# A change to a kernel

A Trainium2 kernel in raw Bass. Each change is traced through the code before it is run; then its result is given, and at the end why.

## The kernel

This version passes the check below. Parts that the changes do not touch are left out, as marked.

~~~python
from contextlib import ExitStack
import concourse.bass as bass
from concourse import mybir
F32 = mybir.dt.float32
F32R = mybir.dt.float32r
BF16 = mybir.dt.bfloat16
I32 = mybir.dt.int32
ALU = mybir.AluOpType
ACT = mybir.ActivationFunctionType
X = mybir.AxisListType.X
ds = bass.ds
P = 128
EPS = 1e-5
def perceiver_kernel(nc, x, ctx_in, Wq, Wkv, Wo, ln1_w, ln1_b, ln2_w, ln2_b,
                     norm_w, norm_b, W_in, conv_w, conv_b, x_proj_w, dt_w, dt_b, A_log, D_skip, W_out,
                     combine_w, top_idx, W1, b1, W2, b2, out):
    B, L, C = x.shape
    S = ctx_in.shape[1]
# ... lines 19 to 21 left out
    CK = C // P
    SJ = S // P
    T = B * L
    TT = T // P
    BP = P // L
    DI = conv_w.shape[0]
    DT = DI // P
    TAPS = conv_w.shape[1]
    NS = A_log.shape[1]
# ... lines 31 to 38 stand in the diff
    assert HP == MISC and C == 2 * P and P == 2 * L and SJ == 8 and TT * P == T == 512
    top = ExitStack()
    with top:
        def sem(name):
            return top.enter_context(nc.semaphore(name))
        def sb(stack, name, shape, dt=F32):
            return stack.enter_context(nc.sbuf_tensor(name, shape, dt))
        def row(v):
            return v.rearrange("(a d) -> a d", a=1)
        ident = sb(top, "ident", [P, P])
        x1 = sb(top, "x1", [P, TT, C])
        q_t = sb(top, "q_t", [P, HP, T])
        psum = top.enter_context(nc.psum_tensor("psum", [P, 8, 512], F32))
# ... lines 52 to 105 left out
        mam = ExitStack()
        room = q_t[:].rearrange("p h t -> p (h t)")
        used = [0]
        def part(*shape):
            size = 1
            for n in shape:
                size *= n
            view = room[:, used[0]:used[0] + size]
            used[0] += size
            return view.rearrange("p (a b) -> p a b", b=shape[-1])
        win = part(CK, 2 * DI)
        wout = part(DT, C)
        wxp = part(DT, NX)
        convw = part(DT, TAPS)
# ... lines 120 to 142 stand in the diff
        trstd = sb(mam, "trstd", [P, TT])
# ... lines 144 to 184 stand in the diff
            "s_id", "s_pstat", "s_pln", "s_platt", "s_pevac", "s_pq", "s_pqe", "s_pwk", "s_pwke", "s_plo"))
        s_cst, s_cmv, s_cvar, s_crs, s_cnm, s_csh, s_cz, s_cw, s_cn, s_khi, s_klo, s_qcur = (sem(n) for n in (
            "s_cst", "s_cmv", "s_cvar", "s_crs", "s_cnm", "s_csh", "s_cz", "s_cw", "s_cn", "s_khi", "s_klo",
            "s_qcur"))
        s_misc, s_mhi, s_mlo = sem("s_misc"), sem("s_mhi"), sem("s_mlo")
        s_latl, s_latm = sem("s_latl"), sem("s_latm")
        (s_lg, s_mx, s_nb, s_exp, s_expl, s_tA, s_tB, s_tC, s_hA, s_hB, s_hC, s_lA, s_lB, s_lC,
         s_den, s_rd, s_pv, s_y, s_yt, s_yte, s_o, s_oe) = (sem(n) for n in (
             "s_lg", "s_mx", "s_nb", "s_exp", "s_expl", "s_tA", "s_tB", "s_tC", "s_hA", "s_hB", "s_hC",
             "s_lA", "s_lB", "s_lC", "s_den", "s_rd", "s_pv", "s_y", "s_yt", "s_yte", "s_o", "s_oe"))
        s_wo, s_woe = sem("s_wo"), sem("s_woe")
        (m_stat, m_ln, m_xt, m_xte, m_xz, m_xze, m_zz, m_conv, m_xc, m_dbc, m_dhi, m_dlo, m_dt0, m_dtu, m_dta,
         m_dtx, m_sel, m_aneg, m_b, m_bs, m_c, m_dec, m_z0, m_drv, m_scan, m_rd, m_acc, m_y, m_out) = (
# ... lines 198 to 206 stand in the diff
            if hp >= n:
                return b, slot, hp - n
            if isinstance(b, int) and b == 0:
                return None
            return b - 1, 1 - slot, hp - n + HP
        def apart(eng):
            eng.sem_inc(s_apart, 1)
        def misc_count(b, m):
            return MISC * b + m + 1
        def misc_dst(slot, m, hi):
# ... lines 217 to 220 left out
            return (kvt_hi if hi else kvt_lo)[slot][:, k, h * 512:(h + 1) * 512]
        def misc_src(m):
            return MB.rearrange("p (a l) -> p a l", l=L) if m < 4 else MB
        def all_steps(loops, body, drain):
            body(0, 0, True, None)
            with loops.Fori(0, B // 2 - 1) as p:
                body(2 * p + 1, 1, True, None)
# ... lines 228 to 233 stand in the diff
            sp.dma_start(x_lat[:], x.rearrange("b l c -> l b c")).then_inc(ld_xlat, 16)
            sp.dma_start(ctx_nat[:], ctx_in[0].rearrange("(p j) c -> p j c", j=SJ)).then_inc(ld_ctx, 16)
            for i, v in enumerate((ln2_w, ln2_b)):
                sp.dma_start(ln2wb[:, i, :], row(v).to_broadcast((L, C))).then_inc(ld_vec2, 16)
            wkv = Wkv.rearrange("(k p) n -> p k n", p=P)
            sp.dma_start(wk_nat[:], wkv[:, :, 0:INNER]).then_inc(ld_wk, 16)
            for i, v in enumerate((ln1_w, ln1_b)):
                sp.dma_start(ln1wb[:, i, :], row(v).to_broadcast((P, C))).then_inc(ld_vec, 16)
            sp.dma_start(wq_sb[:], Wq.rearrange("(k p) n -> p k n", p=P)).then_inc(ld_wq, 16)
            sp.dma_start(wv[:], wkv[:, :, INNER:2 * INNER]).then_inc(ld_wvo, 16)
            sp.dma_start(wo[:], Wo.rearrange("(h p) n -> p h n", p=P)).then_inc(ld_wvo, 16)
            sp.dma_start(x1[:], x.rearrange("(t b) l c -> (b l) t c", b=BP)).then_inc(ld_wvo, 16)
            with sp.Fori(1, B) as b:
                sp.wait_ge(s_misc, MISC * b)
                sp.wait_ge(s_klo, b)
                sp.dma_start(ctx_nat[:], ctx_in[ds(b, 1)].rearrange("a (p j) c -> p (a j) c", j=SJ))\
                    .then_inc(ld_ctx, 16)
            sp.wait_ge(s_qcur, B)
            sp.dma_start(win[:], W_in.rearrange("(k p) n -> p k n", p=P)).then_inc(ld_mam, 16)
            sp.dma_start(wout[:], W_out.rearrange("(k p) n -> p k n", p=P)).then_inc(ld_mam, 16)
            sp.dma_start(wxp[:], x_proj_w.rearrange("(k p) n -> p k n", p=P)).then_inc(ld_mam, 16)
            sp.dma_start(convw[:], conv_w.rearrange("(k p) n -> p k n", p=P)).then_inc(ld_mam, 16)
            with nc.allow_non_contiguous_dma(reason="four short vectors"):
                for i, v in enumerate((conv_b, dt_w, dt_b, D_skip)):
                    sp.dma_start(dvec[:, i, :], v.rearrange("(k p) -> p k", p=P)).then_inc(ld_mam, 16)
# ... lines 259 to 281 stand in the diff
            done = [0]
            def link(ins):
                done[0] += 1
                ins.then_inc(s_pool, 1)
                pool.wait_ge(s_pool, done[0])
            link(pool.memset(ident[:], 0.0))
            pool.affine_select(out=ident[:], in_=ident[:], compare_op=ALU.not_equal, fill=1.0, base=0,
                               pattern=[[-1, P]], channel_multiplier=1).then_inc(s_id, 1)
# ... lines 290 to 300 left out
            def context(b, slot):
# ... lines 302 to 314 left out
                shape = (P, SJ // 2, C)
# ... lines 316 to 331 left out
            pool.tensor_tensor(lat_lo[:], x_lat[:], lat_hi[:].bitcast(F32), ALU.subtract).then_inc(s_plat, 1)
# ... lines 333 to 338 left out
            pool.wait_ge(s_woe, B // 2)
            link(pool.memset(thalf[:], -0.5))
            link(pool.memset(xpad[:], 0.0))
            pool.tensor_scalar(ident_r[:], ident[0:NX, 0:NX], 1.0, 0.0, ALU.mult, ALU.add).then_inc(m_sel, 1)
            pool.wait_ge(m_stat, 1)
            pool.tensor_scalar(tvar[:], tmv[:, :, 1], 1.0, EPS, ALU.mult, ALU.add)
# ... lines 345 to 365 stand in the diff
        @block.vector
        def _(dve):
            done = [0]
            def link(ins):
                done[0] += 1
                ins.then_inc(s_dve, 1)
                dve.wait_ge(s_dve, done[0])
# ... lines 373 to 472 left out
            def drain(b, slot, pair):
                step(b, slot, 0, False, False, pair)
                for hp in (1, 2, 3):
                    p3 = back(b, slot, hp, 3)
                    if p3[0] is not b:
                        dve.wait_ge(s_yt, count(p3[0], p3[2]))
                        dve.tensor_copy(y_t[:], OC[:, 0:C].rearrange("p (k m) -> p k m", k=CK)).then_inc(s_yte, 1)
                    if hp == 3:
                        dve.wait_ge(s_wo, pair + 1)
                        dve.tensor_tensor(x1[:, ds(pair, 1), :], x1[:, ds(pair, 1), :], MB[:, 0:C].unsqueeze(1),
# ... lines 483 to 490 stand in the diff
                    last = dve.tensor_scalar(dst[:, t, :], x1[:, t, :], tmv[:, t, 0:1], rstd[:, t:t + 1],
                                             ALU.subtract, ALU.mult)
            link(last)
            dve.wait_ge(ld_mam, 16 * 11)
            link(dve.tensor_tensor(xn[:], xn[:], nwb[:, 0:1, :].to_broadcast((P, TT, C)), ALU.mult))
            dve.tensor_tensor(xn[:], xn[:], nwb[:, 1:2, :].to_broadcast((P, TT, C)), ALU.add).then_inc(m_ln, 1)
            dve.wait_ge(m_xt, 1)
            link(dve.tensor_copy(xn_t[:], LG))
            dve.sem_inc(m_xte, 1)
            for d in range(DT):
                dve.wait_ge(m_xze, d + 1)
                o = conv[:, d, :].rearrange("p (b l) -> p b l", l=L)
                link(dve.tensor_scalar(o, xpad[:, d, :, 0:L], convw[:, d, 0:1], dvec[:, 0, d:d + 1],
                                       ALU.mult, ALU.add))
                for k in range(1, TAPS):
                    ins = dve.scalar_tensor_tensor(out=o, in0=xpad[:, d, :, k:k + L], scalar=convw[:, d, k:k + 1],
                                                   in1=o, op0=ALU.mult, op1=ALU.add)
# ... lines 508 to 519 stand in the diff
            dve.tensor_tensor(dtx[:], dts[:], xc[:], ALU.mult).then_inc(m_dtx, 1)
            for n in range(NS):
                i = n % 2
                dve.wait_ge(m_z0, n + 1)
                dve.wait_ge(m_drv, n + 1)
                flat = "p a b -> p (a b)"
                dve.tensor_tensor_scan(state[i][:].rearrange(flat), dec[i][:].rearrange(flat),
                                       drive[i][:].rearrange(flat), 0.0, ALU.mult, ALU.add).then_inc(m_scan, 1)
                dve.wait_ge(m_scan, n + 1)
# ... lines 529 to 533 left out
            dve.wait_ge(m_acc, NS)
# ... lines 535 to 537 left out
            dve.tensor_tensor(conv[:], conv[:], zs[:], ALU.mult).then_inc(m_y, 1)
            for t in range(TT):
                dve.wait_ge(m_y, 2 + t)
                link(dve.tensor_tensor(mres[:, t, :], mres[:, t, :], psum[:, 4 + t, 0:C], ALU.add))
                dve.tensor_tensor(x1[:, t, :], x1[:, t, :], mres[:, t, :], ALU.add).then_inc(m_out, 1)
            dve.wait_ge(m_out, TT)
            stats(x1, fstat, fmv, TT).then_inc(f_stat, 1)
            dve.wait_ge(f_rs, 1)
# ... lines 546 to 587 stand in the diff
                act.wait_ge(s_pwk, g + 1)
                act.activation(wk_t[:, 2 * g:2 * g + 2, :], TP[g % 2].rearrange("p (a c) -> p a c", c=C), ACT.Copy)\
                    .then_inc(s_pwke, 1)
            act.wait_ge(s_pevac, 1)
            act.activation(latt_hi[:], LG, ACT.Copy).then_inc(s_pevac, 1)
            for t in range(HP):
                act.wait_ge(s_pq, t + 1)
                act.activation(q_t[:, t, :], psum[:, 4 + t % 2, :], ACT.Copy).then_inc(s_pqe, 1)
            act.wait_ge(s_pqe, HP)
            act.activation(q_cur[:], q_t[:, :, 0:L], ACT.Copy).then_inc(s_qcur, 1)
# ... lines 598 to 602 left out
            def tail_hi(part, now):
                b, slot, hp = now
                u = hp % 2
                turned, high, where, t0, t1 = {"A": (s_tA, s_hA, TP[0], 0, 4), "B": (s_tB, s_hB, TP[1], 4, 8),
# ... lines 607 to 612 left out
            def mean_value(now):
# ... lines 614 to 616 left out
                before = back(b, slot, hp, 1)
# ... lines 618 to 626 left out
            def step(b, slot, hp, live, more, pair):
# ... lines 628 to 635 left out
                if live:
                    act.wait_ge(s_nb, count(b, hp))
                    act.activation(prob[:], LG.rearrange("p a n -> p (a n)"), ACT.Exp,
                                   bias=nbias[slot][:, hp:hp + 1], scale=SCALE,
# ... lines 640 to 642 left out
                    act.activation(prob_lat[hp % 2][:], LAT[:, hp * L:(hp + 1) * L], ACT.Exp,
                                   bias=nbias[slot][:, hp:hp + 1], scale=SCALE,
# ... lines 645 to 661 left out
            act.wait_ge(ld_mam, 16 * 11)
            act.activation(a_neg[:], a_neg[:], ACT.Exp).then_inc(m_aneg, 1)
            act.wait_ge(m_aneg, 1)
            act.activation(a_neg[:], a_neg[:], ACT.Copy, scale=-1.0).then_inc(m_aneg, 1)
            act.wait_ge(m_ln, 1)
            for t in range(2 * DT):
                act.wait_ge(m_xz, t + 1)
                if t < DT:
                    act.activation(xpad[:, t, :, TAPS - 1:], psum[:, t % 2, :].rearrange("p (b l) -> p b l", l=L),
# ... lines 671 to 676 stand in the diff
            act.wait_ge(m_dbc, 1)
            act.activation(dbc_hi[:], psum[0:NX, 2, :], ACT.Copy).then_inc(m_dhi, 1)
            for d in range(DT):
                act.wait_ge(m_dtu, d + 1)
                act.activation(read[0][:, d, :], state[0][:, d, :], ACT.Abs).then_inc(s_act, 1)
            for d in range(DT):
                act.wait_ge(s_act, d + 1)
                act.activation(read[0][:, d, :], read[0][:, d, :], ACT.Exp, scale=-1.0).then_inc(s_act, 1)
            for d in range(DT):
                act.wait_ge(s_act, DT + d + 1)
                act.activation(read[1][:, d, :], read[0][:, d, :], ACT.Ln, bias=1.0).then_inc(m_dta, 1)
            act.wait_ge(m_dtx, 1)
            for n in range(NS):
# ... lines 690 to 693 left out
                act.activation(bmat[i][:], psum[:, 4 + 3 * i, :], ACT.Copy).then_inc(m_bs, 1)
                if n >= 2:
                    act.wait_ge(m_scan, n - 1)
# ... lines 697 to 710 stand in the diff
            pe.wait_ge(ld_wk, 16)
            for g in range(HP // 2):
                if g >= 2:
                    pe.wait_ge(s_pwke, g - 1)
                for a in range(2):
                    for k in range(CK):
                        last = pe.transpose(TP[g % 2][:, (2 * a + k) * P:(2 * a + k + 1) * P],
                                            wk_nat[:, k, (2 * g + a) * P:(2 * g + a + 1) * P], ident[:])
# ... lines 719 to 778 left out
            def turn(now, part):
# ... lines 780 to 786 left out
                before = back(b, slot, hp, 1)
# ... lines 788 to 794 left out
            def times_rows(now):
# ... lines 796 to 799 left out
                before = back(b, slot, hp, 1)
# ... lines 801 to 811 left out
            def turn_value(now):
                b, slot, hp = now
                pe.wait_ge(s_y, count(b, hp))
                before = back(b, slot, hp, 1)
# ... lines 816 to 876 left out
            for k in range(CK):
                for t in range(TT):
                    last = pe.transpose(psum[:, k, t * P:(t + 1) * P], xn[:, t, k * P:(k + 1) * P], ident[:])
            last.then_inc(m_xt, 1)
            pe.wait_ge(m_xte, 1)
            for t in range(2 * DT):
                if t >= 2:
                    pe.wait_ge(m_xze, t - 1)
                for k in range(CK):
# ... lines 886 to 895 stand in the diff
                same = ident_r[:, r:r + 1].to_broadcast((NX, P))
                pe.matmul(where, same, dbc_hi[:], start=True, stop=False)
                return pe.matmul(where, same, dbc_lo[:], start=False, stop=True)
            spread(psum[:, 3, :], 0).then_inc(m_dt0, 1)
            pe.wait_ge(m_xze, 2 * DT)
            pe.wait_ge(m_dtx, 1)
            def spread_in(n):
                if n >= 2:
                    pe.wait_ge(m_bs, n - 1)
                spread(psum[:, 4 + 3 * (n % 2), :], 1 + n).then_inc(m_b, 1)
            def spread_out(n):
# ... lines 907 to 912 stand in the diff
            for n in range(NS):
                if n + 2 < NS:
                    spread_in(n + 2)
                pe.wait_ge(m_rd, n + 1)
                for d in range(DT):
                    last = pe.matmul(psum[:, d, :], ident[:], read[n % 2][:, d, :], start=(n == 0),
                                     stop=(n == NS - 1))
# ... lines 920 to 979 stand in the diff
        'L0_attn_W_out', 'L0_ffn_combine_weights', 'L0_ffn_top_idx', 'L0_ffn_W1', 'L0_ffn_b1', 'L0_ffn_W2',
        'L0_ffn_b2']
_OUTS = [((8, 64, 256), 'float32')]
def kernel(**inputs):
# ... lines 984 to 989 left out
    for name in _INS:
        a = _np.ascontiguousarray(inputs[name])
        arrays[f"in_{name}_dram"] = a
        args.append(nc.dram_tensor(f"in_{name}_dram", a.shape, _mybir.dt.from_np(a.dtype), kind="ExternalInput").ap())
    for i, (shape, dtype) in enumerate(_OUTS):
        dt = _mybir.dt.from_np(_np.dtype(dtype))
        args.append(nc.dram_tensor(f"out_{i}_dram", shape, dt, kind="ExternalOutput").ap())
# ... lines 997 to 1000 left out
~~~

## The check

Each version is built for the chip and then run in the instruction-level simulator with its race detector on. The run must end, and the outputs must be finite and agree with the reference within bounds. A version can fail by a data race, a semaphore race, a deadlock, NaN or inf, wrong values, a read of memory that it has not written, or a refusal by the build. The simulator fills memory that was never written with NaN and refuses most reads of bytes that still belong to an earlier tile.

## Change 1, to the kernel above

~~~diff
--- before.py
+++ after.py
@@ -31,8 +31,10 @@
     NX = x_proj_w.shape[1]
     E, _, FF = W1.shape
     FT = FF // P
-    SLOTS = top_idx.shape[0]
-    SC = SLOTS // P
+    SC = top_idx.shape[0] // P
+    RING = 4
+    EG = E // RING
+    ROUNDS = T // P
     SCALE = float(DH) ** -0.5
     GT = 4
     MISC = 8
@@ -120,23 +122,32 @@
         dvec = part(4, DT)
         a_neg = part(DT, NS)
         nwb = part(2, C)
+        idx_rows = part(3, SC * E)
+        pick = sb(mam, "pick", [P, TT, E, P], F32R)
+        w1, w2 = [sb(mam, "w1_0", [P, CK, FF])], [sb(mam, "w2_0", [P, FT, C])]
+        onehot = sb(mam, "onehot", [P, SC * E, P], BF16)
+        onetile = sb(mam, "onetile", [P, SC * E, TT], BF16)
+        place_f = sb(mam, "place_f", [P, SC * E])
+        tile_f = sb(mam, "tile_f", [P, SC * E])
+        iota_i = sb(mam, "iota_i", [P, P], I32)
+        iota_f = sb(mam, "iota_f", [P, P])
+        before = sb(mam, "before", [P, P], BF16)
+        ones = sb(mam, "ones", [P, P], BF16)
+        valid = sb(mam, "valid", [P, TT, E], BF16)
+        slot_of = sb(mam, "slot_of", [P, TT, E])
+        most = sb(mam, "most", [P, 1])
+        most_i = sb(mam, "most_i", [P, 1], I32)
+        comb = sb(mam, "comb", [P, TT, E])
+        coef = sb(mam, "coef", [P, TT, E])
+        coef_hl = sb(mam, "coef_hl", [P, TT, E, 2], F32R)
+        b1_rows = sb(mam, "b1_rows", [E * FT, P])
+        b1_t = sb(mam, "b1_t", [P, E * FT])
         mres = sb(mam, "mres", [P, TT, C])
-        xn = sb(mam, "xn", [P, TT, C])
-        xn_t = sb(mam, "xn_t", [P, CK, T])
-        xpad = sb(mam, "xpad", [P, DT, B, L + TAPS - 1])
         conv = sb(mam, "conv", [P, DT, T])
-        xc = sb(mam, "xc", [P, DT, T])
-        zs = sb(mam, "zs", [P, DT, T])
-        dts = sb(mam, "dts", [P, DT, T])
-        dtx = sb(mam, "dtx", [P, DT, T])
         ident_r = sb(mam, "ident_r", [NX, NX], F32R)
         dbc_hi = sb(mam, "dbc_hi", [NX, T], F32R)
         dbc_lo = sb(mam, "dbc_lo", [NX, T], F32R)
         bmat = [sb(mam, f"bmat{i}", [P, T]) for i in range(2)]
-        dec = [sb(mam, f"dec{i}", [P, DT, T]) for i in range(2)]
-        drive = [sb(mam, f"drive{i}", [P, DT, T]) for i in range(2)]
-        state = [sb(mam, f"state{i}", [P, DT, T]) for i in range(2)]
-        read = [sb(mam, f"read{i}", [P, DT, T]) for i in range(2)]
         tstat = sb(mam, "tstat", [P, TT, 6])
         tmv = sb(mam, "tmv", [P, TT, 2])
         tvar = sb(mam, "tvar", [P, TT])
@@ -144,41 +155,58 @@
         tvar2 = sb(mam, "tvar2", [P, TT])
         trstd2 = sb(mam, "trstd2", [P, TT])
         thalf = sb(mam, "thalf", [P, TT])
+        front = ExitStack()
+        xn = sb(front, "xn", [P, TT, C])
+        xn_t = sb(front, "xn_t", [P, CK, T])
+        xpad = sb(front, "xpad", [P, DT, B, L + TAPS - 1])
+        front.close()
+        w1.append(sb(mam, "w1_1", [P, CK, FF]))
+        w2.append(sb(mam, "w2_1", [P, FT, C]))
+        sb(mam, "rest_of_front", [P, DT * B * (L + TAPS - 1) + TT * C + CK * T - CK * FF - FT * C])
+        steps = ExitStack()
+        dec = [sb(steps, f"dec{i}", [P, DT, T]) for i in range(2)]
+        drive = [sb(steps, f"drive{i}", [P, DT, T]) for i in range(2)]
+        steps.close()
+        for i in (2, 3):
+            w1.append(sb(mam, f"w1_{i}", [P, CK, FF]))
+            w2.append(sb(mam, f"w2_{i}", [P, FT, C]))
+        res = ExitStack()
+        read = [sb(res, f"read{i}", [P, DT, T]) for i in range(2)]
+        state = [sb(res, f"state{i}", [P, DT, T]) for i in range(2)]
+        res.close()
+        pick_t = sb(mam, "pick_t", [P, E, T], F32R)
+        xg_t = sb(mam, "xg_t", [P, CK, E, P])
+        hid = sb(mam, "hid", [P, FT, P])
+        acc_t = sb(mam, "acc_t", [P, CK, T])
+        oper = ExitStack()
+        dts = sb(oper, "dts", [P, DT, T])
+        dtx = sb(oper, "dtx", [P, DT, T])
+        xc = sb(oper, "xc", [P, DT, T])
+        zs = sb(oper, "zs", [P, DT, T])
+        oper.close()
+        coef_t = sb(mam, "coef_t", [E, T])
+        b2_sb = sb(mam, "b2_sb", [E, C])
+        coef_slot = sb(mam, "coef_slot", [P, E])
+        o_s = sb(mam, "o_s", [P, C])
+        o_hi = sb(mam, "o_hi", [P, C], F32R)
+        o_lo = sb(mam, "o_lo", [P, C], F32R)
+        f_nat = sb(mam, "f_nat", [P, TT, C])
+        f_hi = sb(mam, "f_hi", [P, TT, C], F32R)
+        f_lo = sb(mam, "f_lo", [P, TT, C], F32R)
+        res_nat = sb(mam, "res_nat", [P, TT, C])
+        fstat = sb(mam, "fstat", [P, TT, 6])
+        fmv = sb(mam, "fmv", [P, TT, 2])
+        fvar = sb(mam, "fvar", [P, TT])
+        frstd = sb(mam, "frstd", [P, TT])
+        fhalf = sb(mam, "fhalf", [P, TT])
         mam.close()
-        ffn = ExitStack()
-        w1 = [sb(ffn, f"w1_{i}", [P, CK, FF]) for i in range(2)]
-        w2 = [sb(ffn, f"w2_{i}", [P, FT, C]) for i in range(2)]
-        hid = sb(ffn, "hid", [P, FT, T])
-        f_nat = sb(ffn, "f_nat", [P, TT, C])
-        f_t = sb(ffn, "f_t", [P, CK, T])
-        acc = sb(ffn, "acc", [P, TT, C])
-        b1_rows = sb(ffn, "b1_rows", [E * FT, P])
-        b1_t = sb(ffn, "b1_t", [P, E * FT])
-        b2_sb = sb(ffn, "b2_sb", [E, C])
-        idx_i = sb(ffn, "idx_i", [P, SC, E], I32)
-        idx_f = sb(ffn, "idx_f", [P, SC, E])
-        iota_i = sb(ffn, "iota_i", [P, T], I32)
-        iota_f = sb(ffn, "iota_f", [P, T])
-        onehot = [sb(ffn, f"onehot{i}", [P, SC, T], BF16) for i in range(2)]
-        ones = sb(ffn, "ones", [P, 2], BF16)
-        comb = sb(ffn, "comb", [P, TT, E])
-        coef = sb(ffn, "coef", [P, TT, E])
-        coef_t = sb(ffn, "coef_t", [E, T])
-        fstat = sb(ffn, "fstat", [P, TT, 6])
-        fmv = sb(ffn, "fmv", [P, TT, 2])
-        fvar = sb(ffn, "fvar", [P, TT])
-        frstd = sb(ffn, "frstd", [P, TT])
-        fnm = sb(ffn, "fnm", [P, TT])
-        fshift = sb(ffn, "fshift", [P, TT])
-        fhalf = sb(ffn, "fhalf", [P, TT])
-        ffn.close()
         LG, TP, PV, LAT, OC, MB = psum[:, 0:2, :], [psum[:, 2, :], psum[:, 3, :]], psum[:, 4, 0:C], \
             psum[:, 5, :], psum[:, 6, :], psum[:, 7, :]
         ld_xlat, ld_vec, ld_wq, ld_wk, ld_wvo, ld_ctx = (sem(n) for n in (
             "ld_xlat", "ld_vec", "ld_wq", "ld_wk", "ld_wvo", "ld_ctx"))
         ld_vec2 = sem("ld_vec2")
-        ld_mam, ld_ffn, ld_out = sem("ld_mam"), sem("ld_ffn"), sem("ld_out")
-        ld_e = [sem(f"ld_e{i}") for i in range(2)]
+        ld_mam, ld_idx, ld_comb, ld_b2, ld_out = (sem(n) for n in ("ld_mam", "ld_idx", "ld_comb", "ld_b2", "ld_out"))
+        ld_e = [sem(f"ld_e{i}") for i in range(RING)]
         s_dve, s_pool, s_act, s_pe = sem("s_dve"), sem("s_pool"), sem("s_act"), sem("s_pe")
         s_apart, s_psc, s_plat, m_rs, f_rs = (sem(n) for n in ("s_apart", "s_psc", "s_plat", "m_rs", "f_rs"))
         s_id, s_pstat, s_pln, s_platt, s_pevac, s_pq, s_pqe, s_pwk, s_pwke, s_plo = (sem(n) for n in (
@@ -198,9 +226,11 @@
             sem("m_" + n) for n in (
                 "stat ln xt xte xz xze zz conv xc dbc dhi dlo dt0 dtu dta dtx sel aneg b bs c dec z0 drv scan rd "
                 "acc y out").split())
-        (f_stat, f_ln, f_x, f_xe, f_b1, f_cast, f_iota, f_oh, f_cnt, f_coef, f_ct, f_cte, f_b2, f_h, f_he, f_o,
-         f_oe, f_done) = (sem("f_" + n) for n in (
-             "stat ln x xe b1 cast iota oh cnt coef ct cte b2 h he o oe done").split())
+        r_idx, r_tab, r_oh, r_cnt, r_val, r_pre, r_pos, r_b1, r_b1e = (sem("r_" + n) for n in (
+            "idx tab oh cnt val pre pos b1 b1e").split())
+        (f_stat, f_ln, f_hi_done, f_lo_done, f_hl, f_ct, f_cte, f_pick, f_turn, f_turned, f_cs, f_cse, f_gat, f_gate,
+         f_h, f_he, f_o, f_os, f_oh, f_ol, f_sc, f_sce, f_b2, f_shift, f_all, f_fin, f_done) = (sem("f_" + n) for n in (
+             "stat ln hi lo hl ct cte pick turn turned cs cse gat gate h he o os oh ol sc sce b2 shift all fin done").split())
         def count(b, hp):
             return HP * b + hp + 1
         def back(b, slot, hp, n):
@@ -228,6 +258,12 @@
                 body(2 * p + 2, 0, True, p)
             body(B - 1, 1, False, None)
             drain(B, 0, B // 2 - 1)
+        def further_rounds(eng, do_round):
+            eng.wait_ge(r_pos, 2)
+            longest = eng.value_load(most_i[0:1, 0:1], min_val=0, max_val=T)
+            with eng.If(longest > P):
+                with eng.Fori(1, ROUNDS) as r:
+                    do_round(r)
         block = top.enter_context(nc.Block())
         @block.sync
         def _(sp):
@@ -259,23 +295,35 @@
             sp.dma_start(a_neg[:], A_log.rearrange("(k p) n -> p k n", p=P)).then_inc(ld_mam, 16)
             for i, v in enumerate((norm_w, norm_b)):
                 sp.dma_start(nwb[:, i, :], row(v).to_broadcast((P, C))).then_inc(ld_mam, 16)
-            sp.wait_ge(m_out, TT)
-            sp.dma_start(idx_i[:], top_idx.rearrange("(j p) e -> p j e", p=P)).then_inc(ld_ffn, 16)
-            sp.dma_start(comb[:], combine_w[0:T, :].rearrange("(t p) e -> p t e", p=P)).then_inc(ld_ffn, 16)
-            sp.dma_start(b1_rows[:], b1.rearrange("e (f p) -> (e f) p", p=P)).then_inc(ld_ffn, 16)
-            sp.dma_start(b2_sb[:], b2).then_inc(ld_ffn, 16)
+            with nc.allow_non_contiguous_dma(reason="a short table"):
+                sp.dma_start(idx_rows[:, 0, :].bitcast(I32).rearrange("p (j e) -> p j e", e=E),
+                             top_idx.rearrange("(j p) e -> p j e", p=P)).then_inc(ld_idx, 16)
             def load_expert(e, i):
                 sp.dma_start(w1[i][:], W1[ds(e, 1)].rearrange("a (k p) n -> p (a k) n", p=P)).then_inc(ld_e[i], 16)
                 sp.dma_start(w2[i][:], W2[ds(e, 1)].rearrange("a (k p) n -> p (a k) n", p=P)).then_inc(ld_e[i], 16)
+            sp.wait_ge(s_woe, B // 2)
+            sp.dma_start(comb[:], combine_w[0:T, :].rearrange("(t p) e -> p t e", p=P)).then_inc(ld_comb, 16)
+            sp.dma_start(b1_rows[:], b1.rearrange("e (f p) -> (e f) p", p=P)).then_inc(ld_comb, 16)
             load_expert(0, 0)
+            sp.wait_ge(m_conv, DT)
+            sp.wait_ge(m_xz, 2 * DT)
             load_expert(1, 1)
-            with sp.Fori(1, E // 2) as q:
-                for i in range(2):
-                    sp.wait_ge(f_o, TT * (2 * q - 1 + i))
-                    load_expert(2 * q + i, i)
+            sp.wait_ge(m_scan, NS)
+            load_expert(2, 2)
+            load_expert(3, 3)
+            sp.wait_ge(m_y, 1)
+            sp.dma_start(b2_sb[:], b2).then_inc(ld_b2, 16)
+            for e in range(RING, E):
+                sp.wait_ge(f_o, e - RING + 1)
+                load_expert(e, e % RING)
+            def more_loads(r):
+                for e in range(E):
+                    sp.wait_ge(f_o, E * r + e - RING + 1)
+                    load_expert(e, e % RING)
+            further_rounds(sp, more_loads)
             for t in range(TT):
                 sp.wait_ge(f_done, t + 1)
-                sp.dma_start(out.rearrange("(t b) l c -> t (b l) c", b=BP)[t], acc[:, t, :]).then_inc(ld_out, 16)
+                sp.dma_start(out.rearrange("(t b) l c -> t (b l) c", b=BP)[t], res_nat[:, t, :]).then_inc(ld_out, 16)
             sp.wait_ge(ld_out, 16 * TT)
         @block.gpsimd
         def _(pool):
@@ -345,21 +393,28 @@
             link(pool.tensor_scalar(tvar2[:], tmv[:, :, 1], 1.0 + EPS, EPS * EPS, ALU.mult, ALU.add))
             pool.tensor_tensor(trstd[:], tvar[:], thalf[:], ALU.pow)
             pool.tensor_tensor(trstd2[:], tvar2[:], thalf[:], ALU.pow).then_inc(m_rs, 1)
+            link(pool.memset(ones[:], 1.0))
+            link(pool.affine_select(out=before[:], in_=ones[:], compare_op=ALU.is_ge, fill=0.0, base=0,
+                                    pattern=[[1, P]], channel_multiplier=-1))
+            link(pool.iota(iota_i[:], pattern=[[1, P]], base=0, channel_multiplier=0))
+            link(pool.tensor_copy(iota_f[:], iota_i[:]))
+            pool.sem_inc(r_tab, 1)
+            pool.wait_ge(r_pos, 2)
+            link(pool.tensor_scalar(coef_hl[:, :, :, 0], coef[:], 1.0, 0.0, ALU.mult, ALU.add))
+            pool.tensor_tensor(coef_hl[:, :, :, 1], coef[:], coef_hl[:, :, :, 0].bitcast(F32), ALU.subtract)\
+                .then_inc(f_hl, 1)
             for n in range(NS):
                 i = n % 2
-                pool.wait_ge(m_dec, n + 1)
-                pool.memset(dec[i][:].rearrange("p a (b l) -> p (a b) l", l=L)[:, :, 0:1], 0.0).then_inc(m_z0, 1)
                 pool.wait_ge(m_bs, n + 1)
                 pool.wait_ge(m_dtx, 1)
                 if n >= 2:
                     pool.wait_ge(m_scan, n - 1)
                 pool.tensor_tensor(drive[i][:], dtx[:], bmat[i][:].unsqueeze(1).to_broadcast((P, DT, T)),
                                    ALU.mult).then_inc(m_drv, 1)
+                pool.wait_ge(m_dec, n + 1)
+                pool.memset(dec[i][:].rearrange("p a (b l) -> p (a b) l", l=L)[:, :, 0:1], 0.0).then_inc(m_z0, 1)
             pool.wait_ge(m_out, TT)
             link(pool.memset(fhalf[:], -0.5))
-            link(pool.memset(ones[:], 1.0))
-            link(pool.iota(iota_i[:], pattern=[[1, T]], base=0, channel_multiplier=0))
-            pool.sem_inc(f_iota, 1)
             pool.wait_ge(f_stat, 1)
             link(pool.tensor_scalar(fvar[:], fmv[:, :, 1], 1.0, EPS, ALU.mult, ALU.add))
             pool.tensor_tensor(frstd[:], fvar[:], fhalf[:], ALU.pow).then_inc(f_rs, 1)
@@ -483,8 +538,20 @@
                                           ALU.add).then_inc(s_woe, 1)
             dve.wait_ge(ld_wvo, 48)
             all_steps(dve, body, drain)
+            dve.wait_ge(ld_idx, 16)
+            index = idx_rows[:].bitcast(I32)
+            dve.tensor_scalar(index[:, 1, :], index[:, 0, :], P - 1, None, ALU.bitwise_and)
+            link(dve.tensor_scalar(index[:, 2, :], index[:, 0, :], P.bit_length() - 1, None, ALU.arith_shift_right))
             dve.wait_ge(s_woe, B // 2)
+            dve.tensor_copy(place_f[:], index[:, 1, :])
+            dve.tensor_copy(tile_f[:], index[:, 2, :]).then_inc(r_idx, 1)
             stats(x1, tstat, tmv, TT).then_inc(m_stat, 1)
+            dve.wait_ge(r_tab, 1)
+            dve.wait_ge(r_idx, 1)
+            dve.tensor_tensor(onetile[:], iota_f[:, 0:TT].unsqueeze(1).to_broadcast((P, SC * E, TT)),
+                              tile_f[:].unsqueeze(2).to_broadcast((P, SC * E, TT)), ALU.is_equal)
+            dve.tensor_tensor(onehot[:], iota_f[:].unsqueeze(1).to_broadcast((P, SC * E, P)),
+                              place_f[:].unsqueeze(2).to_broadcast((P, SC * E, P)), ALU.is_equal).then_inc(r_oh, 1)
             dve.wait_ge(m_rs, 1)
             for rstd, dst in ((trstd2, xn), (trstd, mres)):
                 for t in range(TT):
@@ -508,12 +575,37 @@
                     if k < TAPS - 1:
                         link(ins)
                 ins.then_inc(m_conv, 1)
+            dve.wait_ge(r_cnt, 1)
+            counts = psum[:, 7, 0:TT * E].rearrange("p (e t) -> p t e", t=TT)
+            dve.tensor_scalar(valid[:], counts, 1.0, None, ALU.min).then_inc(r_val, 1)
+            dve.wait_ge(ld_comb, 32)
+            dve.tensor_tensor(coef[:], counts, comb[:], ALU.mult).then_inc(r_val, 1)
             dve.wait_ge(m_dhi, 1)
             dve.tensor_tensor(dbc_lo[:], psum[0:NX, 2, :], dbc_hi[:].bitcast(F32), ALU.subtract).then_inc(m_dlo, 1)
+            dve.wait_ge(r_pre, 1)
+            link(dve.tensor_tensor(slot_of[:], psum[:, 7, 64:64 + TT * E].rearrange("p (t e) -> p t e", e=E),
+                                   valid[:], ALU.mult))
+            dve.tensor_scalar(slot_of[:], slot_of[:], 1.0, None, ALU.subtract).then_inc(r_pos, 1)
+            link(dve.tensor_reduce(most[:], psum[:, 7, 128:128 + E], X, ALU.max))
+            dve.tensor_copy(most_i[:], most[:]).then_inc(r_pos, 1)
             dve.wait_ge(m_dt0, 1)
             for d in range(DT):
                 dve.tensor_scalar(state[0][:, d, :], psum[:, 3, :], dvec[:, 1, d:d + 1], dvec[:, 2, d:d + 1],
                                   ALU.mult, ALU.add).then_inc(m_dtu, 1)
+            def picks(r):
+                if not isinstance(r, int):
+                    dve.wait_ge(f_cs, r)
+                    dve.wait_ge(f_gat, EG * CK * r)
+                    apart(dve)
+                    dve.tensor_scalar(slot_of[:], slot_of[:], -float(P), None, ALU.add).then_inc(f_shift, 1)
+                    dve.wait_ge(f_shift, r)
+                    apart(dve)
+                dve.tensor_tensor(pick[:].rearrange("p t e s -> p (t e) s"),
+                                  iota_f[:].unsqueeze(1).to_broadcast((P, TT * E, P)),
+                                  slot_of[:].rearrange("p t e -> p (t e)").unsqueeze(2).to_broadcast((P, TT * E, P)),
+                                  ALU.is_equal).then_inc(f_pick, 1)
+            dve.wait_ge(r_pos, 2)
+            picks(0)
             dve.wait_ge(m_dta, DT)
             link(dve.scalar_tensor_tensor(out=dts[:], in0=state[0][:], scalar=0.0, in1=read[1][:],
                                           op0=ALU.max, op1=ALU.add))
@@ -546,42 +638,44 @@
             for t in range(TT):
                 last = dve.tensor_scalar(f_nat[:, t, :], x1[:, t, :], fmv[:, t, 0:1], frstd[:, t:t + 1],
                                          ALU.subtract, ALU.mult)
-            last.then_inc(f_ln, 1)
-            dve.wait_ge(ld_ffn, 64)
-            dve.tensor_copy(idx_f[:], idx_i[:]).then_inc(f_cast, 1)
-            dve.wait_ge(f_iota, 1)
-            dve.tensor_copy(iota_f[:], iota_i[:]).then_inc(f_cast, 1)
-            dve.wait_ge(f_cast, 2)
-            for e in range(E):
-                if e >= 2:
-                    dve.wait_ge(f_cnt, e - 1)
-                for j in range(SC):
-                    last = dve.tensor_scalar(onehot[e % 2][:, j, :], iota_f[:], idx_f[:, j, e:e + 1], None,
-                                             ALU.is_equal)
-                last.then_inc(f_oh, 1)
-            dve.wait_ge(f_cnt, E)
-            dve.tensor_tensor(coef[:], psum[:, 4, 0:TT * E].rearrange("p (e t) -> p t e", t=TT), comb[:], ALU.mult)\
-                .then_inc(f_coef, 1)
-            dve.wait_ge(f_x, 1)
-            dve.tensor_copy(f_t[:], LG).then_inc(f_xe, 1)
-            dve.wait_ge(f_b1, 1)
-            dve.tensor_copy(b1_t[:], psum[:, 5, 0:E * FT]).then_inc(f_xe, 1)
-            dve.wait_ge(f_ct, 1)
-            dve.tensor_copy(coef_t[:], psum[0:E, 6, :]).then_inc(f_cte, 1)
+                last.then_inc(f_ln, 1)
             for t in range(TT):
-                dve.wait_ge(f_b2, t + 1)
-                dve.tensor_tensor(acc[:, t, :], x1[:, t, :], psum[:, 4 + t, 0:C], ALU.add).then_inc(f_oe, 1)
-            with dve.Fori(0, E // 2) as q:
-                for i in range(2):
-                    for t in range(TT):
-                        dve.wait_ge(f_o, TT * (2 * q + i) + t + 1)
-                        dve.wait_ge(f_oe, TT * (2 * q + i + 1) )
-                        dve.scalar_tensor_tensor(out=acc[:, t, :], in0=psum[:, 4 + t, 0:C],
-                                                 scalar=coef[:, t, ds(2 * q + i, 1)], in1=acc[:, t, :],
-                                                 op0=ALU.mult, op1=ALU.add).then_inc(f_oe, 1)
+                dve.wait_ge(f_hi_done, t + 1)
+                dve.tensor_tensor(f_lo[:, t, :], f_nat[:, t, :], f_hi[:, t, :].bitcast(F32), ALU.subtract)\
+                    .then_inc(f_lo_done, 1)
+            for k in range(CK):
+                dve.wait_ge(f_b2, k + 1)
+                dve.tensor_copy(acc_t[:, k, :], psum[:, 6 + k, :]).then_inc(f_sce, 1)
+            def expert_round(r):
+                dve.wait_ge(f_cs, r + 1)
+                apart(dve)
+                dve.tensor_reduce(coef_slot[:], psum[:, 4, 0:2 * E].rearrange("p (e h) -> p e h", h=2), X, ALU.add)\
+                    .then_inc(f_cse, 1)
+                dve.wait_ge(f_cse, r + 1)
+                apart(dve)
+                with dve.Fori(0, EG) as q:
+                    for i in range(RING):
+                        e = E * r + RING * q + i
+                        dve.wait_ge(f_o, e + 1)
+                        dve.tensor_scalar(o_s[:], psum[:, 4 + i % 2, 0:C], coef_slot[:, ds(RING * q + i, 1)], None,
+                                          ALU.mult).then_inc(f_os, 1)
+                        dve.wait_ge(f_oh, e + 1)
+                        dve.tensor_tensor(o_lo[:], o_s[:], o_hi[:].bitcast(F32), ALU.subtract).then_inc(f_ol, 1)
+                    dve.wait_ge(f_sc, EG * r + q + 1)
+                    dve.wait_ge(f_sce, CK * (EG * r + q + 1))
+                    for k in range(CK):
+                        dve.tensor_tensor(acc_t[:, k, :], acc_t[:, k, :], psum[:, 6 + k, :], ALU.add)\
+                            .then_inc(f_sce, 1)
+                dve.wait_ge(f_sce, CK * (EG * (r + 1) + 1))
+            expert_round(0)
+            def next_round(r):
+                picks(r)
+                expert_round(r)
+            further_rounds(dve, next_round)
+            dve.sem_inc(f_all, ROUNDS)
             for t in range(TT):
-                dve.wait_ge(f_oe, TT * E + t + 1)
-                dve.sem_inc(f_done, 1)
+                dve.wait_ge(f_fin, t + 1)
+                dve.tensor_tensor(res_nat[:, t, :], x1[:, t, :], psum[:, t, 0:C], ALU.add).then_inc(f_done, 1)
         @block.scalar
         def _(act):
             for g in range(HP // 2):
@@ -671,6 +765,8 @@
                                    ACT.Copy).then_inc(m_xze, 1)
                 else:
                     act.activation(zs[:, t - DT, :], psum[:, t % 2, :], ACT.Silu).then_inc(m_xze, 1)
+            act.wait_ge(r_b1, 1)
+            act.activation(b1_t[:], psum[:, 6, 0:E * FT], ACT.Copy).then_inc(r_b1e, 1)
             for d in range(DT):
                 act.wait_ge(m_conv, d + 1)
                 act.activation(xc[:, d, :], conv[:, d, :], ACT.Silu).then_inc(m_xc, 1)
@@ -697,14 +793,39 @@
                 for d in range(DT):
                     last = act.activation(dec[i][:, d, :], dts[:, d, :], ACT.Exp, scale=a_neg[:, d, n:n + 1])
                 last.then_inc(m_dec, 1)
-            act.wait_ge(f_xe, 2)
-            with act.Fori(0, E // 2) as q:
-                for i in range(2):
-                    e = 2 * q + i
-                    for f in range(FT):
-                        act.wait_ge(f_h, FT * e + f + 1)
-                        act.activation(hid[:, f, :], psum[:, f % 4, :], ACT.Gelu_apprx_tanh,
-                                       bias=b1_t[:, ds(FT * e + f, 1)]).then_inc(f_he, 1)
+            def turned(r, half):
+                for e in range(half * RING, (half + 1) * RING):
+                    act.wait_ge(f_turn, E * r + e + 1)
+                    act.activation(pick_t[:, e, :], psum[:, 4 + e % RING, :], ACT.Copy).then_inc(f_turned, 1)
+            def expert_round(r):
+                for g in range(EG):
+                    for k in range(CK):
+                        act.wait_ge(f_gat, CK * EG * r + CK * g + k + 1)
+                        act.activation(xg_t[:, k, g * RING:(g + 1) * RING, :],
+                                       psum[:, CK * g + k, :].rearrange("p (e s) -> p e s", s=P), ACT.Copy)\
+                            .then_inc(f_gate, 1)
+                with act.Fori(0, EG) as q:
+                    for i in range(RING):
+                        e = E * r + RING * q + i
+                        for f in range(FT):
+                            act.wait_ge(f_h, FT * e + f + 1)
+                            act.activation(hid[:, f, :], psum[:, f % 4, 0:P], ACT.Gelu_apprx_tanh,
+                                           bias=b1_t[:, ds(FT * (RING * q + i) + f, 1)]).then_inc(f_he, 1)
+                        act.wait_ge(f_os, e + 1)
+                        act.activation(o_hi[:], o_s[:], ACT.Copy).then_inc(f_oh, 1)
+            turned(0, 0)
+            turned(0, 1)
+            act.wait_ge(f_ct, 1)
+            act.activation(coef_t[:], psum[0:E, 5, :], ACT.Copy).then_inc(f_cte, 1)
+            for t in range(TT):
+                act.wait_ge(f_ln, t + 1)
+                act.activation(f_hi[:, t, :], f_nat[:, t, :], ACT.Copy).then_inc(f_hi_done, 1)
+            expert_round(0)
+            def next_round(r):
+                turned(r, 0)
+                turned(r, 1)
+                expert_round(r)
+            further_rounds(act, next_round)
         @block.tensor
         def _(pe):
             pe.wait_ge(s_id, 1)
@@ -886,10 +1007,28 @@
                     last = pe.matmul(psum[:, t % 2, :], win[:, k, t * P:(t + 1) * P], xn_t[:, k, :],
                                      start=(k == 0), stop=(k == CK - 1))
                 last.then_inc(m_xz, 1)
+            pe.wait_ge(ld_comb, 32)
+            pe.transpose(psum[:, 6, 0:E * FT], b1_rows[:], ident[0:E * FT, 0:E * FT]).then_inc(r_b1, 1)
+            pe.wait_ge(r_oh, 1)
+            for e in range(E):
+                for j in range(SC):
+                    last = pe.matmul(psum[:, 7, e * TT:(e + 1) * TT], onehot[:, j * E + e, :],
+                                     onetile[:, j * E + e, :], start=(j == 0), stop=(j == SC - 1))
+            last.then_inc(r_cnt, 1)
             for d in range(DT):
                 pe.wait_ge(m_xc, d + 1)
                 last = pe.matmul(psum[0:NX, 2, :], wxp[:, d, :], xc[:, d, :], start=(d == 0), stop=(d == DT - 1))
             last.then_inc(m_dbc, 1)
+            pe.wait_ge(r_val, 2)
+            upto = psum[:, 7, 64:64 + TT * E].rearrange("p (t e) -> p t e", e=E)
+            pe.matmul(upto, before[:], valid[:], start=True, stop=False)
+            for t in range(TT - 1):
+                pe.matmul(upto[:, t + 1:, :], ones[:], valid[:, t:t + 1, :].to_broadcast((P, TT - 1 - t, E)),
+                          start=False, stop=(t == TT - 2))
+            for t in range(TT):
+                last = pe.matmul(psum[:, 7, 128:128 + E], ones[:], valid[:, t, :], start=(t == 0),
+                                 stop=(t == TT - 1))
+            last.then_inc(r_pre, 1)
             pe.wait_ge(m_dlo, 1)
             pe.wait_ge(m_sel, 1)
             def spread(where, r):
@@ -907,6 +1046,8 @@
                 if n >= 2:
                     pe.wait_ge(m_rd, n - 1)
                 spread(psum[:, 5 + n % 2, :], 1 + NS + n).then_inc(m_c, 1)
+            pe.wait_ge(r_pos, 2)
+            pe.wait_ge(r_b1e, 1)
             for n in range(2):
                 spread_in(n)
                 spread_out(n)
@@ -920,60 +1061,103 @@
                 last.then_inc(m_acc, 1)
                 if n + 2 < NS:
                     spread_out(n + 2)
+            def turn_picks(r, half):
+                for e in range(half * RING, (half + 1) * RING):
+                    if half == 1:
+                        pe.wait_ge(f_turned, E * r + e - RING + 1)
+                    for t in range(TT):
+                        last = pe.transpose(psum[:, 4 + e % RING, t * P:(t + 1) * P], pick[:, t, e, :].bitcast(F32),
+                                            ident[:])
+                    last.then_inc(f_turn, 1)
+            pe.wait_ge(f_pick, 1)
+            pe.wait_ge(m_bs, NS)
+            pe.wait_ge(m_rd, NS)
+            turn_picks(0, 0)
             pe.wait_ge(m_y, 1)
             for t in range(TT):
+                pe.wait_ge(f_turned, t + 1)
                 for d in range(DT):
                     last = pe.matmul(psum[:, 4 + t, 0:C], conv[:, d, t * P:(t + 1) * P], wout[:, d, :],
                                      start=(d == 0), stop=(d == DT - 1))
                 last.then_inc(m_y, 1)
+            def slot_weights(r):
+                pe.wait_ge(f_hl, 1)
+                pe.wait_ge(f_turned, E * r + RING + 1)
+                for e in range(E):
+                    for t in range(TT):
+                        last = pe.matmul(psum[:, 4, 2 * e:2 * e + 2], pick[:, t, e, :], coef_hl[:, t, e, :],
+                                         start=(t == 0), stop=(t == TT - 1))
+                last.then_inc(f_cs, 1)
+            def expert_round(r):
+                for g in range(EG):
+                    for k in range(CK):
+                        for t in range(TT):
+                            for part in (f_hi, f_lo):
+                                last = pe.matmul(psum[:, CK * g + k, :], part[:, t, k * P:(k + 1) * P],
+                                                 pick[:, t, g * RING:(g + 1) * RING, :].rearrange("p e s -> p (e s)"),
+                                                 start=(t == 0 and part is f_hi), stop=(t == TT - 1 and part is f_lo))
+                        last.then_inc(f_gat, 1)
+                pe.wait_ge(f_gate, CK * EG * (r + 1))
+                def to_tokens(q, i):
+                    pe.wait_ge(f_ol, E * r + RING * q + i + 1)
+                    if i == 0:
+                        pe.wait_ge(f_sce, CK * (EG * r + q + 1))
+                    for k in range(CK):
+                        for part in (o_hi, o_lo):
+                            last = pe.matmul(psum[:, 6 + k, :], part[:, k * P:(k + 1) * P],
+                                             pick_t[:, ds(RING * q + i, 1), :].rearrange("p e t -> p (e t)"),
+                                             start=(i == 0 and part is o_hi), stop=(i == RING - 1 and part is o_lo))
+                    return last
+                apart(pe)
+                with pe.Fori(0, EG) as q:
+                    for i in range(RING):
+                        e = E * r + RING * q + i
+                        pe.wait_ge(ld_e[i], 32 * (EG * r + q + 1))
+                        for f in range(FT):
+                            if f >= 4:
+                                pe.wait_ge(f_he, FT * e + f - 3)
+                            for k in range(CK):
+                                last = pe.matmul(psum[:, f % 4, 0:P], w1[i][:, k, f * P:(f + 1) * P],
+                                                 xg_t[:, k, ds(RING * q + i, 1), :].rearrange("p e s -> p (e s)"),
+                                                 start=(k == 0), stop=(k == CK - 1))
+                            last.then_inc(f_h, 1)
+                        if i > 0:
+                            to_tokens(q, i - 1)
+                        pe.wait_ge(f_he, FT * (e + 1))
+                        if i == 0:
+                            pe.wait_ge(f_cse, r + 1)
+                        for f in range(FT):
+                            last = pe.matmul(psum[:, 4 + i % 2, 0:C], hid[:, f, :], w2[i][:, f, :],
+                                             start=(f == 0), stop=(f == FT - 1))
+                        last.then_inc(f_o, 1)
+                    to_tokens(q, RING - 1).then_inc(f_sc, 1)
             pe.wait_ge(m_out, TT)
-            pe.wait_ge(f_iota, 1)
-            for e in range(E):
-                pe.wait_ge(f_oh, e + 1)
-                for t in range(TT):
-                    for j in range(SC):
-                        last = pe.matmul(psum[:, 4, e * TT + t:e * TT + t + 1],
-                                         onehot[e % 2][:, j, t * P:(t + 1) * P], ones[:, 0:1],
-                                         start=(j == 0), stop=(j == SC - 1))
-                last.then_inc(f_cnt, 1)
-            pe.wait_ge(f_ln, 1)
-            for k in range(CK):
-                for t in range(TT):
-                    last = pe.transpose(psum[:, k, t * P:(t + 1) * P], f_nat[:, t, k * P:(k + 1) * P], ident[:])
-            last.then_inc(f_x, 1)
-            pe.wait_ge(ld_ffn, 64)
-            pe.transpose(psum[:, 5, 0:E * FT], b1_rows[:], ident[0:E * FT, 0:E * FT]).then_inc(f_b1, 1)
-            pe.wait_ge(f_coef, 1)
+            turn_picks(0, 1)
+            slot_weights(0)
+            pe.wait_ge(f_turned, E)
             for t in range(TT):
-                last = pe.transpose(psum[0:E, 6, t * P:(t + 1) * P], coef[:, t, :], ident[:])
+                last = pe.transpose(psum[0:E, 5, t * P:(t + 1) * P], coef[:, t, :], ident[:])
             last.then_inc(f_ct, 1)
             pe.wait_ge(f_cte, 1)
-            pe.wait_ge(f_xe, 2)
+            pe.wait_ge(ld_b2, 16)
+            for k in range(CK):
+                pe.matmul(psum[:, 6 + k, :], b2_sb[:, k * P:(k + 1) * P], coef_t[:], start=True, stop=True)\
+                    .then_inc(f_b2, 1)
+            pe.wait_ge(f_lo_done, TT)
+            expert_round(0)
+            def next_round(r):
+                pe.wait_ge(f_pick, r + 1)
+                pe.wait_ge(f_sce, CK * (EG * r + 1))
+                turn_picks(r, 0)
+                turn_picks(r, 1)
+                slot_weights(r)
+                expert_round(r)
+            further_rounds(pe, next_round)
+            pe.wait_ge(f_all, ROUNDS)
             for t in range(TT):
-                pe.matmul(psum[:, 4 + t, 0:C], coef_t[:, t * P:(t + 1) * P], b2_sb[:], start=True, stop=True)\
-                    .then_inc(f_b2, 1)
-            with pe.Fori(0, E // 2) as q:
-                for i in range(2):
-                    e = 2 * q + i
-                    pe.wait_ge(ld_e[i], 32 * (q + 1))
-                    for f in range(FT):
-                        if f >= 4:
-                            pe.wait_ge(f_he, FT * e + f - 3)
-                        elif i == 1:
-                            pe.wait_ge(f_he, FT * e)
-                        else:
-                            pe.wait_ge(f_he, FT * e)
-                        for k in range(CK):
-                            last = pe.matmul(psum[:, f % 4, :], w1[i][:, k, f * P:(f + 1) * P], f_t[:, k, :],
-                                             start=(k == 0), stop=(k == CK - 1))
-                        last.then_inc(f_h, 1)
-                    pe.wait_ge(f_he, FT * e + FT)
-                    for t in range(TT):
-                        pe.wait_ge(f_oe, TT * e + t + 1)
-                        for f in range(FT):
-                            last = pe.matmul(psum[:, 4 + t, 0:C], hid[:, f, t * P:(t + 1) * P], w2[i][:, f, :],
-                                             start=(f == 0), stop=(f == FT - 1))
-                        last.then_inc(f_o, 1)
+                for k in range(CK):
+                    last = pe.transpose(psum[:, t, k * P:(k + 1) * P], acc_t[:, k, t * P:(t + 1) * P], ident[:])
+                last.then_inc(f_fin, 1)
 _INS = ['x', 'ctx_1024', 'L0_xattn_Wq', 'L0_xattn_Wkv', 'L0_xattn_Wo', 'L0_xattn_ln1_w', 'L0_xattn_ln1_b',
         'L0_xattn_ln2_w', 'L0_xattn_ln2_b', 'L0_attn_norm_w', 'L0_attn_norm_b', 'L0_attn_W_in', 'L0_attn_conv_w',
         'L0_attn_conv_b', 'L0_attn_x_proj_w', 'L0_attn_dt_w', 'L0_attn_dt_b', 'L0_attn_A_log', 'L0_attn_D',
~~~

### Trace

1. Hunks, in order.
- Constants: `RING = 4`, `EG = E // RING`, `ROUNDS = 4`.
- New `mam` tiles (`pick`, `w1_0`, `w2_0`, routing tables); `idx_rows` joins the `q_t` room.
- Overlays: `w1_1/w2_1` on `xn, xn_t, xpad`; `w*_2, w*_3` on `dec, drive`; `pick_t, xg_t, hid, acc_t` on `read, state`; the FFN tiles on `dts, dtx, xc, zs`.
- New `ld_*`, `r_*`, `f_*` semaphores; `further_rounds` with `value_load`, `If`, `Fori`.
- SP: early index, `comb`, `b1_rows` and expert loads; output from `res_nat`.
- Pool: `ones, before, iota, coef_hl`; the `dec` memset moves behind `drive`.
- DVE: index split, one-hots, bank 7 reads, `picks`, expert rounds.
- ACT: `b1_t` from bank 6, `turned`, `xg_t`, `o_hi`.
- PE: counts and prefix sums in bank 7, turns, gather, scatter, final transposes.

2. Sizes. Two halves of `RING` imply E = 8, EG = 2. DT and FF are not printed. DT = 4, FF = 1024, TAPS = 4 fit the overlays: `rest_of_front` = 2144 + 2048 − 4096 = 96 floats; `dec` + `drive` = 8192 = two expert pairs; `read` + `state` = 8192 = 4096 + 2048 + 1024 + 1024. The FFN tiles end near float 5690 of the 8192 in `oper`, short of `zs`. With NS = 16, NX = 33 the room uses 3812 of 4096; `idx_rows` takes 24·SC, which fits to SC = 11. `mam` is about 168 KiB + 2 KiB·SC, the printed `top` tiles 20.5 KiB; lines 52 to 105 are left out, so no total can be formed from the print.

3. Do early writes hit live attention buffers? `idx_rows` loads after `sp.wait_ge(s_qcur, B)`, the last copy out of `q_t`. `comb`, `b1_rows`, expert 0, `place_f`, `ones` and `onehot` follow a wait on `s_woe, B // 2`, which the final `x1` add of the drain increments. The attention allocations are left out.

4. Overlay loads. Expert 1 waits `m_conv, DT` (last `xpad` read) and `m_xz, 2 * DT` (last `xn_t` read; the `xn` transposes precede it, and the Trainium skill, TensorE: Matmul & The Clock Gate, states that matmuls end in program order). Experts 2 and 3 wait `m_scan, NS`; scan 15 itself waited `m_z0` and `m_drv` 16, so Pool's reordered writes are done. `b2_sb` waits `m_y, 1`, after every use of `dts`. Each has its closing line.

5. Bank 7. Counts fill columns 0:32 after `r_oh`, one group per e, each finished before the next `start`. DVE reads after `r_cnt`; PE opens columns 64:96 only after `r_val, 2`. That group is complete before the `start` at column 128, which clears bits and leaves data (the Trainium skill, PSUM — Partial Sum Buffer). DVE reads after `r_pre`, which also orders its read of `valid`. `spread_in(1)` writes bank 7 after `r_pos, 2`; `spread_out(1)` writes bank 6 after `r_b1e`. No two engines meet on either bank.

6. Is there a cycle in the routing? Pool: `m_stat` → `m_rs` → `r_tab`. DVE raises `m_stat` before waiting `r_tab`. PE: `ld_comb, 32` → `r_oh` → `r_cnt` → `m_xc` → `r_val` → `r_pre` → `m_dlo`. DVE: `m_conv` → `r_cnt` → `r_val` → `m_dhi` → `r_pre`. ACT takes `r_b1` before `m_conv`, and PE raises it without DVE. Every wait has an earlier source. `pool.sem_inc(r_tab, 1)` follows a `link`, so `iota_f` has landed.

7. Values. `index & 127` and `index >> 7` give place and tile; an index of 512 or more gives tile 4 or more and matches no column. `before[p, c]` is 1 for c ≥ p, so `upto` is an inclusive count, plus whole earlier tiles; `slot_of` is 0-based, −1 where invalid. `coef` = counts × `comb`, as before. Empty slots give a finite expert output times a coefficient of 0. `acc_t` starts as `b2_sb`ᵀ·`coef_t`, column t·128 + p, matching `pick_t`. Indices agree.

8. Turns. `turn_picks(0, 0)` writes banks 4 to 7 after `m_bs, NS` and `m_rd, NS`. ACT then writes `pick_t[:, 0:4]` over `read0`, last read by PE matmuls ahead of the `f_turn` transposes. Lines 529 to 533 and 535 to 537 are left out. The output matmul into bank 4+t waits `f_turned, t + 1`. Half 1 follows `m_out, TT`. `slot_weights(0)` waits `f_turned` 5, the read of e = 4 from bank 4. Bank 5 and the bias matmuls into 6, 7 follow `f_turned, E`. ACT's `f_hi` sits behind `f_ct`, which needs only `m_out`, `f_hl` and ACT's own turns, so DVE's `f_hi_done` wait is met.

9. Expert loop, r = 0.
- e = 0: W1 banks 0 to 3 after `f_gate` 4; bank 4 after `f_cse` 1; `to_tokens(0, 0)` after `f_ol` 1 and `f_sce` 2, the two `acc_t` copies.
- e = 2: bank 4 was read for `o_s` of e = 0; PE has waited `f_ol` 2.
- `o_s`, `o_hi`, `o_lo` are single buffers. Their writes for e follow `f_o` e+1, and `to_tokens(e−1)` with its `f_ol` wait precedes that W2 group on PE.
- `hid` for e follows `f_h`, issued behind W2(e−1); banks f < 4 are covered by `f_he, FT * (e + 1)` of the previous expert.
- e = 4: `ld_e[0]` 64; SP reloaded after `f_o` 1, W2(0). `to_tokens(1, 0)` waits `f_sce` 4, raised after `f_sc` 1.
- e = 7: `f_sc` 2, `f_sce` 6 = `CK * (EG + 1)`; `sem_inc(f_all)` follows that wait.
The counts match throughout.

10. Further rounds, r = 1. All four engines load `most_i` after `r_pos, 2` and branch alike. `picks` waits `f_cs` 1 and `f_gat` 4, past all readers of `pick`. PE waits `f_pick` 2 and `f_sce` 6. SP waits `f_o` 5 for e = 0, the end of expert 4 in slot 0; PE expects `ld_e` 96. W2 into bank 5 follows `f_gate` 8, behind the turns on ACT's FIFO queue. Consistent.

11. Legality. Pool touches SBUF only. Each DVE instruction has at most one PSUM input; PSUM writes are fp32; matmul outputs span at most 512 columns. Each float32r tile is written under its own name by a compute engine before its matmul. Semaphores rise from about 119 to about 141, below the 256 on the core, of which some are reserved. On a two-column float32r matmul, a register offset on a moving operand, `value_load` on PE and register supply in nested loops, the Trainium skill does not say; these stay open.

12. No fault follows from the printed lines. Remaining risk, in order: a build refusal on the open operands, registers or space, then a race against left-out lines. The riskiest new access is the load of experts 2 and 3 over `dec` and `drive`, closed by `sp.wait_ge(m_scan, NS)`. The version is expected to pass.

Verdict before the run: it passes the check (chance of passing: 60 in 100).

### Result

The version passed the check.

## Why change 1 passed

A near version failed with a data race:

~~~text
RaceCondition: Single-core race (core 0)
READ(acc_t) without proper synchronization with prior op WRITE(acc_t) which is DVE instruction #946, but this READ is only synchronized with DVE instructions through #945.
Prior Instruction I-1664 : DVE TensorTensor wait:S[f_sce]>=R[DVE_tmp_1661] out=[dt.float32@acc_t_set:[[1024, 128], [1, 512]]] in=[dt.float32@acc_t_set:[[1024, 128], [1, 512]], dt.float32@psum_set+3072:[[4096, 128], [1, 512]]] op=AluOpType.add  update:S[f_sce]++1
[cut]
~~~

From that version to this one:

~~~diff
--- before.py
+++ after.py
@@ -667,4 +667,5 @@
                         dve.tensor_tensor(acc_t[:, k, :], acc_t[:, k, :], psum[:, 6 + k, :], ALU.add)\
                             .then_inc(f_sce, 1)
+                dve.wait_ge(f_sce, CK * (EG * (r + 1) + 1))
             expert_round(0)
             def next_round(r):
~~~

The last writes of `acc_t` are the DVE adds that close each group, `dve.tensor_tensor(acc_t[:, k, :], acc_t[:, k, :], psum[:, 6 + k, :], ALU.add)`, each raising `f_sce`. The final PE transposes read `acc_t` behind `pe.wait_ge(f_all, ROUNDS)` alone, and `f_all` is raised by `dve.sem_inc(f_all, ROUNDS)`, which is attached to no engine instruction. The Trainium skill, PSUM — Partial Sum Buffer, states the rule: a sequencer-side increment can fire once earlier instructions are dispatched, before they complete.

The line that keeps it right is `dve.wait_ge(f_sce, CK * (EG * (r + 1) + 1))`. With CK = 2, and EG = 2 as inferred, round 0 waits for 6: two copies plus four adds. It is also the last line of each further round, so every path reaches `sem_inc` with the adds complete.

The near version lacks that line. Its message names a DVE add into `acc_t` from `psum_set+3072`, bank 6 at 512 floats a bank, so k = 0, and a read ordered only through #945 while the write is #946. The reader is cut from the message; it is likely the first final transpose, which reads `acc_t[:, 0, ...]`. Message and skill page agree. The effect on a chip is not run.

The trace in hindsight. Step 9 decided it: `f_sce` 6 = 2 copies + 4 adds, with `sem_inc(f_all)` behind that wait. No step's conclusion is found false; step 6 is loose where it says that PE raises `r_b1` without DVE, since that transpose stands behind `pe.wait_ge(m_xte, 1)`, which DVE raises before its `m_conv` work. Step 12 ranked the loads over `dec` and `drive` as riskiest; the near run points to the `acc_t` handoff instead. The pass settles step 11's doubts and step 2's space total for the build and simulator only. Step 2 guessed DT, FF, TAPS, NS and NX, and steps 4, 5 and 8 to 10 inherit those sizes or E = 8; steps 3 and 8 rested on left-out lines. The printed lines do not settle whether `longest > P` held, so step 10's further rounds stay unconfirmed.

To carry over. Where a change hands a buffer that an engine's compute instructions wrote to another engine through a bare `sem_inc`, check that the same engine first passes a wait that covers the last write (such as one on its completion semaphore, at its full count) or an explicit drain, on every path (loop exit and skipped branch) that reaches the increment.
